# A change to a kernel

A Trainium2 kernel in raw Bass. Each change is traced through the code before it is run; then its result is given, and at the end why.

## The inputs

From the reference program:

~~~python
kernel_name = 'mk_seq_preln_d1_jaxref_r8_da3bb0'
~~~

The reference program's inputs, by name, type and shape:

~~~text
L0_attn_x: float32 [8, 512, 128]
L0_attn_Wq: float32 [128, 128]
L0_attn_bq: float32 [128]
L0_attn_Wk: float32 [128, 128]
L0_attn_bk: float32 [128]
L0_attn_Wv: float32 [128, 128]
L0_attn_bv: float32 [128]
L0_attn_Wo: float32 [128, 128]
L0_attn_bo: float32 [128]
L0_ffn_Wg_s: float32 [256, 128]
L0_ffn_Wu_s: float32 [256, 128]
L0_ffn_Wd_s: float32 [128, 256]
L0_ffn_Wg: float32 [8, 256, 128]
L0_ffn_Wu: float32 [8, 256, 128]
L0_ffn_Wd: float32 [8, 128, 256]
L0_ffn_Wr: float32 [8, 128]
L0_ffn_rb: float32 [8]
~~~

## The kernel

This version passes the check below. Parts that the changes do not touch are left out, as marked.

~~~python
from contextlib import ExitStack
import numpy as np
import concourse.bass as bass
from concourse import mybir
ALU = mybir.AluOpType
ACT = mybir.ActivationFunctionType
AX = mybir.AxisListType
F32 = mybir.dt.float32
F16 = mybir.dt.float16
U32 = mybir.dt.uint32
I32 = mybir.dt.int32
P = 128
ROWS, SEQ, DM = 8, 512, 128
HEADS, DK = 16, 8
GROUPS, PER = 4, 4
TT = SEQ // P
EXP, HID, CH = 9, 256, 2
ROUTED = EXP - 1
PAD = ROUTED + 6
EPS = 1e-5
GRID = 128.0
MAGIC_K, MAGIC_Q = 1.5 * 2.0 ** 15, 2.0 ** 15
KSCALE = 8.0
QSCALE = (GRID / KSCALE) * 30.0 / (np.sqrt(DK) * 2.0 * np.pi)
SIN_SCALE = -float(np.nextafter(np.float32(2.0 * np.pi / GRID), np.float32(0.0)))
PAIRS = HEADS // 2
SUM_ROW, BACK_ROW = 24, 25
def two_halves(hi, lo):
    bits = np.array([lo, hi], np.float16).view(np.float32)
    return float(bits[0])
TWO_MAGIC_Q = two_halves(MAGIC_Q, MAGIC_Q)
TWO_MAGIC_K = two_halves(MAGIC_K, MAGIC_K)
TWO_BACK_K = -two_halves(-MAGIC_K, -MAGIC_K)
XSCALE, WSCALE = 256.0, 64.0
HSCALE = 16.0
UNSCALE = 1.0 / (XSCALE * WSCALE)
DOWN_UNSCALE = 1.0 / (HSCALE * WSCALE)
WCOLS = 2 * HID + CH * DM
TO_WHOLE = 1.5 * 2.0 ** 23
SLOTS = 2 * GROUPS * TT
UNITS = SLOTS // 2
RING = 4
LAG = 4
LAST_SUMS = {0: 14, 2: 15}
TAIL = ROWS * SLOTS
TAIL_SUMS = {0: 14, 1: 15}
S_XT1, S_COPYX1, S_Q, S_SCALEQ, S_K, S_SCALEK, S_V = 1, 2, 3, 4, 8, 9, 11
S_QHI, S_QLO, S_KHI, S_PLACEV, S_KLO, S_KNEG = 5, 6, 10, 13, 16, 17
S_STOREQ, S_LOADQ, S_STOREK, S_LOADK = 7, 12, 18, 22
S_STATS1, S_AGGR1, S_POW1, S_APPLY1, S_ADDBO = 27, 28, 28, 29, 31
S_COPYO, S_OUT, S_RES, S_STATS2, S_AGGR2, S_POW2, S_APPLY2, S_XHI, S_XLO = 3, 6, 7, 8, 9, 9, 11, 14, 15
S_XT2, S_COPYX2, S_ROUTE, S_LOGIT, S_TANH, S_TOP, S_CHOOSE = 16, 17, 19, 20, 20, 21, 22
S_PREFIX, S_DISPATCH, S_SCATTER = 23, 24, 27
E_COPYO, E_OUT, E_RES, E_POW2, E_APPLY2, E_XS = 1, 3, 3, 4, 5, 5
E_XT2, E_COPYX2, E_ROUTE, E_LOGIT, E_TANH, E_TOP = 9, 9, 11, 11, 11, 12
E_TILES = 12
PLACE_AT = {1: 2, 3: 3, 9: 4, 11: 5, 17: 6, 19: 7}
FIRST_SHIFT = 2
PREP_FIRST, PREP_EVERY = 12, 4
ROUTE_GROUPS = [(0, 1), (2, 3), (4, 5), (6,)]
DENSE = 7
GROUP_OF = {j: g for g, rows in enumerate(ROUTE_GROUPS) for j in rows}
GTILES = [2 * TT * len(rows) + ROUTED - 1 for rows in ROUTE_GROUPS]
MAXT = max(GTILES)
MAXN = TT * max(len(rows) for rows in ROUTE_GROUPS)
XT, HR, HB, YR = 5, 5, 8, 6
BATCH = 6
BANKS = 3
def token_tile(g, j, t):
    return MAXN - TT * len(ROUTE_GROUPS[g]) + TT * ROUTE_GROUPS[g].index(j) + t
def scatter_slot(g, k):
    return SLOTS * (ROUTE_GROUPS[g][-1] + 1) + S_SCATTER + k
SCATTERS = [2 * TT * len(rows) for rows in ROUTE_GROUPS]
SHARED, SPARSE, FULL = "shared", "sparse", "full"
def plan():
    shared = [(SLOTS * (j + 1) + S_COPYX2 + 3, (SHARED, j, t, None)) for j in range(ROWS - 1) for t in range(TT)]
    sparse = [(scatter_slot(g, SCATTERS[g]) + 8, (SPARSE, g, i, None)) for g in range(len(ROUTE_GROUPS)) for i in range(GTILES[g])]
    tiles, slots = [], []
    for a in range(SLOTS + 1, TAIL, 2):
        urgent = shared and a >= SLOTS * (shared[0][1][1] + 2) + 24
        queue = shared if urgent else sparse if sparse and sparse[0][0] <= a else shared
        if queue and queue[0][0] <= a:
            tiles.append(queue.pop(0)[1])
            slots.append(a)
    late = [tile for _, tile in shared]
    dense = [(SHARED, DENSE, t, None) for t in range(TT)] + [(FULL, DENSE, t, e) for t in range(TT) for e in range(ROUTED)]
    a = TAIL
    while sparse or late or dense:
        ready = sparse and sparse[0][0] <= a
        other = not ready or (a - TAIL) % 3 == 0
        if late and other:
            tiles.append(late.pop(0))
            slots.append(a)
        elif a >= TAIL + E_TILES and dense and other:
            tiles.append(dense.pop(0))
            slots.append(a)
        elif ready:
            tiles.append(sparse.pop(0)[1])
            slots.append(a)
        a += 1
    return tiles, slots
TILES, GU_SLOT = plan()
NT = len(TILES)
def down_slots():
    out = []
    for a in GU_SLOT:
        a = a + 6
        out.append(max(a, out[-1]) if out else a)
    return out
D_SLOT = down_slots()
HID_SLOT = GU_SLOT
ROUTED_TILES = [i for i, tile in enumerate(TILES) if tile[0] == SPARSE]
RANK = {i: r for r, i in enumerate(ROUTED_TILES)}
D_MAIN = sum(a < TAIL + 2 for a in D_SLOT)
GU_MAIN = sum(a < TAIL + 2 for a in GU_SLOT)
LAST_TILE = {}
for _i, _tile in enumerate(TILES):
    LAST_TILE[_tile[:2]] = _i
END = D_SLOT[-1] + 1
def batches():
    return [(g, a, min(a + BATCH, GTILES[g])) for g in range(len(ROUTE_GROUPS)) for a in range(0, GTILES[g], BATCH)]
BATCHES = batches()
def row_slots():
    out = []
    for r, i in enumerate(ROUTED_TILES):
        g = TILES[i][1]
        a = scatter_slot(g, SCATTERS[g]) + 1
        if r >= XT:
            a = max(a, GU_SLOT[ROUTED_TILES[r - XT]] + 1)
        out.append(max(a, out[-1]) if out else a)
    return out
ROW_SLOT = row_slots()
Y_SLOT = [D_SLOT[i] + 1 for i in ROUTED_TILES]
LAST_RANK = [RANK[LAST_TILE[SPARSE, g]] for g in range(len(ROUTE_GROUPS))]
def gather_slots():
    taken = {scatter_slot(g, k) for g in range(len(ROUTE_GROUPS)) for k in range(SCATTERS[g])}
    out = []
    for g in range(len(ROUTE_GROUPS)):
        a, mine = Y_SLOT[LAST_RANK[g]] + 6, []
        while len(mine) < SCATTERS[g]:
            if a not in taken:
                mine.append(a)
                taken.add(a)
            a += 1
        out.append(mine)
    return out
GATHER_SLOT = gather_slots()
GATHERS_BEFORE = [sum(SCATTERS[:g]) for g in range(len(ROUTE_GROUPS))]
def combine_slot(g, row):
    last = GATHER_SLOT[g][2 * TT * (row + 1) - 1]
    return max(last + 3, D_SLOT[-1] + 1) if g == len(ROUTE_GROUPS) - 1 else last + 8
END = max(END, combine_slot(len(ROUTE_GROUPS) - 1, 0) + 3)
HI_ACT = [i for i, a in enumerate(HID_SLOT) if a >= TAIL + 2]
_gathering = {a for slots in GATHER_SLOT for a in slots}
LO_DVE = [i for i in HI_ACT if HID_SLOT[i] + 1 in _gathering or HID_SLOT[i] >= GATHER_SLOT[-1][0]]
HI_DVE = [i for i in range(NT) if i not in HI_ACT]
LO_POOL = [i for i in range(NT) if i not in LO_DVE]
LO_SLOT = [a + 1 if i in HI_ACT else a for i, a in enumerate(HID_SLOT)]
def at(slots):
    found = {}
    for i, a in enumerate(slots):
        found.setdefault(a, []).append(i)
    return found
GU_AT, D_AT, HID_AT, LO_AT = at(GU_SLOT), at(D_SLOT), at(HID_SLOT), at(LO_SLOT)
ROWS_AT, Y_AT = at(ROW_SLOT), at(Y_SLOT)
BATCH_AT = at([GU_SLOT[TILES.index((SPARSE, g, first, None))] - 1 for g, first, _ in BATCHES])
for _j in range(ROWS - 1):
    assert _j + 2 >= ROWS or GU_SLOT[LAST_TILE[SHARED, _j]] < SLOTS * (_j + 3) + S_XT2
def scatters_at(a):
    return [(g, k // (2 * TT), k // 2 % TT, k % 2) for g in range(len(ROUTE_GROUPS))
            for k in [a - scatter_slot(g, 0)] if 0 <= k < SCATTERS[g]]
def gathers_at(a):
    return [(g, k // (2 * TT), k // 2 % TT, k % 2) for g in range(len(ROUTE_GROUPS))
            for k, slot in enumerate(GATHER_SLOT[g]) if slot == a]
def combines_at(a):
    return [(g, row) for g, rows in enumerate(ROUTE_GROUPS) for row in range(len(rows)) if combine_slot(g, row) == a]
def combined_rows(g, row):
    return sum(len(rows) for rows in ROUTE_GROUPS[:g]) + row + 1
def prep_at(a):
    e, off = divmod(a - PREP_FIRST, PREP_EVERY)
    return e if 0 <= e < EXP and off == 0 else None
def sine_attention_moe_kernel(nc, x, wq, bq, wk, bk, wv, bv, wo, bo, wgu, wd, wr, rb, ident, out):
    with ExitStack() as ctx:
        def sb(name, shape, dt=F32):
            return ctx.enter_context(nc.sbuf_tensor(name, shape, dt))
        def ps(name, shape):
            return ctx.enter_context(nc.psum_tensor(name, shape, F32))
        def sem(name):
            return ctx.enter_context(nc.semaphore(name))
        def sems(name, n):
            return [sem(f"{name}{i}") for i in range(n)]
        def dram(name, shape, dt):
            return nc.dram_tensor(name, shape, dt, kind="Internal").ap()
        score = [ps(f"score{i}", [P, 2, SEQ]) for i in range(2)]
        o_ps, g_ps, d_ps, r_ps = (ps(n, [P, SEQ]) for n in ("o_ps", "g_ps", "d_ps", "r_ps"))
        g_banks = [g_ps[:, :], score[0][:, 0, :], score[0][:, 1, :]]
        d_banks = [d_ps[:, :], score[1][:, 0, :], score[1][:, 1, :]]
        x_all = sb("x_all", [P, ROWS * TT * DM])
        keys = [sb(f"keys{i}", [P, PAIRS, SEQ], F16) for i in range(2)]
# ... lines 200 to 231 left out
        y_sb = [sb(f"y_sb{i}", [P, DM]) for i in range(YR)]
        y_back = sb("y_back", [P, MAXN * 2, DM])
        stage = [y_back[:, :, :].rearrange("p t n -> p (t n)")[:, i * WCOLS:(i + 1) * WCOLS] for i in range(2)]
        zeros = sb("zeros", [P, 2 * DM], F16)
        logit, tanh_z = sb("logit", [P, TT, ROUTED]), sb("tanh_z", [P, TT, ROUTED])
# ... lines 237 to 239 left out
        weight = [sb(f"weight{i}", [P, MAXN, ROUTED]) for i in range(2)]
        place = [[sb(f"place{i}{c}", [P, MAXN], U32) for c in "ab"] for i in range(len(ROUTE_GROUPS))]
        share = [[sb(f"share{i}{c}", [P, MAXN]) for c in "ab"] for i in range(len(ROUTE_GROUPS))]
        expert = [sb(f"expert{i}", [P, MAXT], I32) for i in range(len(ROUTE_GROUPS))]
        spread, whole = sb("spread", [P, ROUTED]), sb("whole", [P, ROUTED])
        scan = [sb(f"scan{i}", [P, 2 * ROUTED]) for i in range(4)]
        before = sb("before", [P, ROUTED])
# ... lines 247 to 253 left out
        x_sorted = [dram(f"x_sorted{i}", (MAXT * P, 2 * DM), F16) for i in range(2)]
        y_sorted = [dram(f"y_sorted{i}", (MAXT * P, DM), F32) for i in range(2)]
        ld_x0, ld_x1, ld_x, ld_id, ld_qk, ld_wv, ld_small, ld_wo, ld_r = (
            sem(n) for n in ("ld_x0", "ld_x1", "ld_x", "ld_id", "ld_qk", "ld_wv", "ld_small", "ld_wo", "ld_r"))
        zeroed, lanes, consts, table_step = sem("zeroed"), sem("lanes"), sem("consts"), sem("table_step")
        magic_step, magic_rows, bias_ready = sem("magic_step"), sem("magic_rows"), sem("bias_ready")
        staged, w_hi_ready, w_split = sems("staged", 2), sem("w_hi_ready"), sem("w_split")
        stats_done, mv_done, var_ready, rstd_ready = (
            sems(n, 2) for n in ("stats_done", "mv_done", "var_ready", "rstd_ready"))
        xn_ready, xs_ready, x_hi_ready, pack_ready = (sem(n) for n in ("xn_ready", "xs_ready", "x_hi_ready", "pack_ready"))
        res_ready = sem("res_ready")
        xt1_done, xt_ready = sem("xt1_done"), sem("xt_ready")
        q_done, k_done, v_done = sem("q_done"), sem("k_done"), sem("v_done")
        qf_ready, kf_ready, v_ready = sem("qf_ready"), sem("kf_ready"), sem("v_ready")
        q_hi_ready, k_hi_ready = sem("q_hi_ready"), sem("k_hi_ready")
        q_split, k_split, k_negated = sem("q_split"), sem("k_split"), sem("k_negated")
        q_stored, k_stored = sem("q_stored"), sem("k_stored")
        puts_clear, puts_ready, put_done = sem("puts_clear"), sem("puts_ready"), sem("put_done")
        q_placed, k_placed, q_loaded, k_loaded = sem("q_placed"), sem("k_placed"), sem("q_loaded"), sem("k_loaded")
        scored, sined, summed = sem("scored"), sem("sined"), sem("summed")
        o_ready, y_done, x1_done = sem("o_ready"), sem("y_done"), sem("x1_done")
        xt2_done, x2t_ready = sem("xt2_done"), sem("x2t_ready")
        r_done, logit_ready, tanh_ready = sem("r_done"), sem("logit_ready"), sem("tanh_ready")
        top_step, mask_ready, weight_ready = sem("top_step"), sem("mask_ready"), sem("weight_ready")
        ranked, pos_ready, place_step, places_ready, experts_ready, shares_ready = (
            sem(n) for n in ("ranked", "pos_ready", "place_step", "places_ready", "experts_ready", "shares_ready"))
        cleared, scattered, gathered = sem("cleared"), sem("scattered"), sems("gathered", 2)
        xt_loaded, y_stored = sems("xt_loaded", XT), sems("y_stored", YR)
        gu_done, gate_ready, hid_ready, hi_by_dve, hi_by_act, lo_by_pool, lo_by_dve, down_done, d_read = (
            sem(n) for n in ("gu_done", "gate_ready", "hid_ready", "hi_by_dve", "hi_by_act", "lo_by_pool", "lo_by_dve", "down_done", "d_read"))
        half_summed, combined, out_stored = sem("half_summed"), sem("combined"), sem("out_stored")
        def x_row(b):
            return x_all[:, b * TT * DM:(b + 1) * TT * DM]
        def x_tile(b, t):
            return x_all[:, (b * TT + t) * DM:(b * TT + t + 1) * DM]
        block = ctx.enter_context(nc.Block())
        def gu_bank(i):
            return g_banks[i % BANKS] if i >= GU_MAIN else g_ps[:, :]
        def d_bank(i):
            return (d_banks[i % BANKS] if i >= D_MAIN else d_ps[:, :])[:, 0:DM]
        def weights_of(e, first, end):
            at = (ROUTED if e == 0 else e - 1) * 2 * WCOLS
            return w_all[:, at + first:at + end]
        def wait_hi(engine, i):
            if i in HI_ACT:
                engine.wait_ge(hi_by_act, HI_ACT.index(i) + 1)
            else:
                engine.wait_ge(hi_by_dve, HI_DVE.index(i) + 1)
        def wait_lo(engine, i):
            if i in LO_DVE:
                engine.wait_ge(lo_by_dve, LO_DVE.index(i) + 1)
            else:
                engine.wait_ge(lo_by_pool, LO_POOL.index(i) + 1)
        def scattered_by(g):
            return 16 * (GATHERS_BEFORE[g] + SCATTERS[g])
        @block.sync
        def _(sync):
            x_tiles = x.rearrange("b (t p) d -> p b t d", p=P)
            out_rows = out.rearrange("b (t p) d -> p b t d", p=P)
            def load_x(b, loaded):
                sync.dma_start(x_row(b).rearrange("p (t d) -> p t d", t=TT), x_tiles[:, b]).then_inc(loaded, 16)
            def store_k(n):
                sync.wait_ge(k_split, n + 1)
                sync.dma_start(k_three[:, 0:2], k_parts[:, :, :]).then_inc(k_stored, 16)
                sync.dma_start(k_three[:, 2:3], k_parts[:, 0:1, :]).then_inc(k_stored, 16)
                sync.wait_ge(k_negated, n)
                sync.dma_start(k_four[:, 0:2], k_minus[:, :, :]).then_inc(k_stored, 16)
                sync.dma_start(k_four[:, 2:4], k_minus[:, :, :]).then_inc(k_stored, 16)
            def store_q(n):
                sync.wait_ge(q_split, n + 1)
                hi, lo = (q_parts[:, i:i + 1, :] for i in range(2))
                sync.dma_start(q_four[:, 0:2], hi.broadcast_to([P, 2, SEQ])).then_inc(q_stored, 16)
                sync.dma_start(q_four[:, 2:4], lo.broadcast_to([P, 2, SEQ])).then_inc(q_stored, 16)
                sync.dma_start(q_three[:, 0:2], hi.broadcast_to([P, 2, SEQ])).then_inc(q_stored, 16)
                sync.dma_start(q_three[:, 2:3], lo).then_inc(q_stored, 16)
            def load_heads(tile, three, four, pairs, loaded):
                for i in range(2):
                    for row, n, store in ((0, 3, three), (32, 4, four)):
                        heads = store.rearrange("(j i d) g t -> i (d g) j t", j=PAIRS, i=2)
                        row += 64 * i
                        sync.dma_start(tile[row:row + DK * n, pairs, :], heads[i][:, pairs, :]).then_inc(loaded, 16)
            def load_queries(n):
                sync.wait_ge(q_stored, 64 * n)
                if n == 1:
                    sync.wait_ge(magic_rows, 2)
                load_heads(queries[n % 2], q_three, q_four, slice(0, PAIRS), q_loaded)
            def load_keys(n):
                sync.wait_ge(k_stored, 64 * n)
                load_heads(keys[n % 2], k_three, k_four, slice(0, PAIRS), k_loaded)
            def stage_weights(e):
                if e >= 2:
                    sync.wait_ge(w_split, e - 1)
                mine = stage[e % 2]
                sync.dma_start(mine[:, 0:2 * HID], wgu[e]).then_inc(staged[e % 2], 16)
                sync.dma_start(mine[:, 2 * HID:].rearrange("p (c n) -> p c n", c=CH),
                               wd[e].rearrange("(c p) n -> p c n", p=P)).then_inc(staged[e % 2], 16)
            def load_rows(r):
                _, g, tile, _ = TILES[ROUTED_TILES[r]]
                sync.wait_ge(scattered, scattered_by(g))
                if r >= XT:
                    sync.wait_ge(gu_done, ROUTED_TILES[r - XT] + 1)
                sync.dma_start_transpose(xt[r % XT][:, :, :], x_sorted[g % 2][tile * P:(tile + 1) * P, :]).then_inc(xt_loaded[r % XT], 16)
            def clear(i):
                sync.wait_ge(zeroed, 1)
                sync.dma_start(x_sorted[i].rearrange("(t p) n -> p t n", p=P),
                               zeros[:, :].unsqueeze(1).broadcast_to([P, MAXT, 2 * DM])).then_inc(cleared, 16)
            def store_y(r):
                i = ROUTED_TILES[r]
                _, g, tile, _ = TILES[i]
                if tile == 0 and g >= 2:
                    for row in range(len(ROUTE_GROUPS[g - 2])):
                        sync.wait_ge(gathered[row], 16 * 2 * TT * (g - 1))
                sync.wait_ge(d_read, i + 1)
                sync.dma_start(y_sorted[g % 2][tile * P:(tile + 1) * P, :], y_sb[r % YR][:, :]).then_inc(y_stored[r % YR], 16)
            def store_row(j, count):
                sync.wait_ge(combined, count)
                sync.dma_start(out_rows[:, j], x_row(j).rearrange("p (t d) -> p t d", t=TT)).then_inc(out_stored, 16)
            def store_last(t):
                sync.wait_ge(d_read, TILES.index((FULL, DENSE, t, ROUTED - 1)) + 1)
                sync.dma_start(out_rows[:, DENSE, t], x_tile(DENSE, t)).then_inc(out_stored, 16)
            load_x(0, ld_x0)
            sync.dma_start(wv_s[:, :], wv).then_inc(ld_wv, 16)
            sync.dma_start(bv_s[:, :], bv.partition_broadcast(P)).then_inc(ld_small, 16)
            sync.dma_start(bo_s[:, :], bo.partition_broadcast(P)).then_inc(ld_small, 16)
            sync.dma_start(rb_s[:, :], rb.partition_broadcast(P)).then_inc(ld_small, 16)
            sync.dma_start(wr_s[:, :], wr).then_inc(ld_r, 16)
            sync.dma_start(wo_s[:, :], wo).then_inc(ld_wo, 16)
            load_x(1, ld_x1)
            for a in range(END + 1):
                b, s = divmod(a, SLOTS)
                ahead = s - FIRST_SHIFT if b == 0 else s
                for r in ROWS_AT.get(a, ()):
                    load_rows(r)
                for r in Y_AT.get(a, ()):
                    store_y(r)
                if s == 2 and b + 2 < ROWS:
                    load_x(b + 2, ld_x)
                if a in (PREP_FIRST - 6, PREP_FIRST - 4):
                    stage_weights((a - PREP_FIRST + 6) // 2)
                if a in (SLOTS + 16, SLOTS + 18):
                    clear((a - SLOTS - 16) // 2)
                if b + 1 < ROWS:
                    if ahead == S_STOREQ:
                        store_q(b + 1)
                    if ahead == S_LOADQ:
                        load_queries(b + 1)
                    if ahead == S_STOREK:
                        store_k(b + 1)
                    if ahead == S_LOADK:
                        load_keys(b + 1)
                e = prep_at(a - 2)
                if e is not None and e + 2 < EXP:
                    stage_weights(e + 2)
                for g, row in combines_at(a - 2):
                    store_row(ROUTE_GROUPS[g][row], combined_rows(g, row))
                for t in range(TT):
                    if D_SLOT[TILES.index((FULL, DENSE, t, ROUTED - 1))] == a:
                        store_last(t)
            sync.wait_ge(out_stored, 16 * (ROWS - 1 + TT))
            sync.wait_ge(q_stored, 64 * (ROWS - 1))
            sync.wait_ge(k_stored, 64 * (ROWS - 1))
            for i in range(YR):
                sync.wait_ge(y_stored[i], 16 * len(range(i, len(ROUTED_TILES), YR)))
        @block.tensor
        def _(pe):
            def xt1(n):
                pe.wait_ge(xn_ready, 2 * n + 2)
                if n == 1 or n == 2:
                    pe.wait_ge(v_ready, n)
                    pe.wait_ge(q_placed, 1)
                if n >= 3:
                    pe.wait_ge(logit_ready, n - 2)
                    pe.wait_ge(pos_ready, sum(rows[-1] <= n - 3 for rows in ROUTE_GROUPS))
                for t in range(TT):
                    mm = pe.transpose(r_ps[:, t * P:(t + 1) * P], xn[:, t, :], id_s[:, :])
                mm.then_inc(xt1_done, 1)
            def project_q(n, bank):
                pe.wait_ge(xt_ready, n + 1)
                pe.matmul(bank, wq_s[:, :], xn_t[:, :], start=True, stop=True).then_inc(q_done, 1)
            def project_k(n, bank):
                if n:
                    pe.wait_ge(qf_ready, n + 1)
                if n >= 2:
                    pe.wait_ge(x1_done, n - 1)
                pe.matmul(bank, wk_s[:, :], xn_t[:, :], start=True, stop=True).then_inc(k_done, 1)
            def project_v(n, bank):
                if n:
                    pe.wait_ge(kf_ready, n + 1)
                for t in range(TT):
                    mm = pe.matmul(bank[:, t * P:(t + 1) * P], xn_t[:, t * P:(t + 1) * P], wv_s[:, :],
                                   start=True, stop=True)
                mm.then_inc(v_done, 1)
            def scores(b, u):
# ... lines 447 to 457 left out
                for i in range(2):
                    rows = slice(64 * i, 64 * i + 64)
                    mm = pe.matmul(score[h][:, i, :], keys[b % 2][rows, 2 * j + h, kt * P:(kt + 1) * P],
                                   queries[b % 2][rows, 2 * j + h, :], start=True, stop=True)
                mm.then_inc(scored, 1)
            def sum_values(b, k):
# ... lines 464 to 474 left out
            def project_out(j):
                pe.wait_ge(o_ready, j + 1)
                if j + 2 < ROWS:
                    pe.wait_ge(qf_ready, j + 3)
                else:
                    pe.wait_ge(logit_ready, j)
                    pe.wait_ge(pos_ready, sum(rows[-1] <= j - 1 for rows in ROUTE_GROUPS))
                for t in range(TT):
                    mm = pe.matmul(r_ps[:, t * P:(t + 1) * P], o_t[:, t * P:(t + 1) * P], wo_s[:, :],
                                   start=True, stop=True)
                mm.then_inc(y_done, 1)
# ... lines 486 to 497 left out
            def route(j):
                pe.wait_ge(x2t_ready, j + 1)
                x_t = x2_t[j % 2]
                for t in range(TT):
                    here = r_ps[:, t * ROUTED:(t + 1) * ROUTED]
                    hi, lo = (x_t[:, half * SEQ + t * P:half * SEQ + (t + 1) * P] for half in range(2))
                    pe.matmul(here, hi, wr_hi[:, :], start=True, stop=False)
                    pe.matmul(here, hi, wr_lo[:, :], start=False, stop=False)
                    pe.matmul(here, lo, wr_hi[:, :], start=False, stop=False)
                    mm = pe.matmul(here, lo, wr_lo[:, :], start=False, stop=True)
                mm.then_inc(r_done, 1)
# ... lines 509 to 523 left out
            def look_up(g, first, end):
                pe.wait_ge(experts_ready, g + 1)
                _, found = nc.values_load_multi_w_load_instructions(
                    expert[g][0:1, first:end], engines=[mybir.EngineType.PE], min_val=0, max_val=(ROUTED - 1) * 2 * WCOLS,
                    skip_runtime_bounds_check_because="tile_experts clamps the table")
                for k, value in enumerate(found):
                    place_of[g, first + k] = value
            def columns(i, first):
                kind, row, t, e = TILES[i]
                if kind == SPARSE:
                    return w_all[:, bass.ds(place_of[row, t] + first, P)]
                return weights_of(e + 1 if kind == FULL else 0, first, first + P)
# ... lines 536 to 572 left out
            def put_heads(bank, hi_place, lo_place, pair, halves):
                pe.matmul(bank, hi_place[:, pair, :], halves[:, 0, :], start=True, stop=False)
                pe.matmul(bank, lo_place[:, pair, :], halves[:, 1, :], start=False, stop=True).then_inc(put_done, 1)
            def put_keys(pair, bank):
                put_heads(bank, put_k_hi, put_k_lo, pair, first_k)
            def put_queries(pair, bank):
                put_heads(bank, put_q_hi, put_q_lo, pair, first_q)
# ... lines 580 to 594 left out
            pe.wait_ge(ld_wo, 16)
            for a in range(END + 1):
                b, s = divmod(a, SLOTS)
                tail = a - TAIL
# ... lines 599 to 644 left out
        def _(act):
            def copy_xt(n):
                act.wait_ge(xt1_done, n + 1)
                if n:
                    act.wait_ge(v_done, n)
                act.activation(xn_t[:, :], r_ps[:, :], ACT.Copy).then_inc(xt_ready, 1)
            def scale_q(n, bank):
                act.wait_ge(q_done, n + 1)
                if n:
                    act.wait_ge(q_split, n)
                act.activation(qf[:, :], bank, ACT.Identity, bias=bqs[:, 0:1], scale=float(QSCALE)).then_inc(qf_ready, 1)
            def scale_k(n, bank):
                act.wait_ge(k_done, n + 1)
                if n:
                    act.wait_ge(k_split, n)
                act.activation(kf[:, :], bank, ACT.Identity, bias=bks[:, 0:1], scale=KSCALE).then_inc(kf_ready, 1)
            def sine(b, u):
                k = u // 2
                act.wait_ge(scored, b * SLOTS + u + 1)
                if b or k >= RING:
                    act.wait_ge(summed, b * UNITS + k - RING + 1)
                act.activation(attn[k % RING][:, 2 * (u % 2):2 * (u % 2) + 2, :], score[u % 2][:, :, :], ACT.Sin,
                               scale=SIN_SCALE).then_inc(sined, 1)
            def copy_o(j):
                act.wait_ge(summed, j * UNITS + UNITS)
                if j:
                    act.wait_ge(y_done, j)
                act.activation(o_t[:, :], o_ps[:, :], ACT.Copy).then_inc(o_ready, 1)
            def copy_x2(j):
                act.wait_ge(xt2_done, j + 1)
                act.activation(x2_t[j % 2][:, :], r_ps[:, :].bitcast(F16), ACT.Copy).then_inc(x2t_ready, 1)
            def tanh_half(j):
                act.wait_ge(logit_ready, j + 1)
                act.activation(tanh_z[:, :, :], logit[:, :, :], ACT.Tanh, scale=0.5).then_inc(tanh_ready, 1)
            def silu(i):
                act.wait_ge(gu_done, i + 1)
                if i >= 2:
                    act.wait_ge(hid_ready, i - 1)
                act.activation(gate[i % 2][:, :], gu_bank(i)[:, 0:HID], ACT.Silu, scale=UNSCALE).then_inc(gate_ready, 1)
            def hidden_hi(i):
                act.wait_ge(hid_ready, i + 1)
                act.wait_ge(down_done, i - HB + 1)
                act.activation(hid_hi[i % HB][:, :], hid[i % HR][:, :], ACT.Copy).then_inc(hi_by_act, 1)
# ... lines 688 to 700 left out
            for pair, bank in enumerate((r_ps[:, :], score[1][:, 1, :])):
                act.wait_ge(put_done, 3 + pair)
                act.activation(queries[0][:, pair, :], bank, ACT.Identity, bias=q_rest[:, 0:1], scale=1.0).then_inc(q_placed, 1)
            for a in range(END + 1):
                b, s = divmod(a, SLOTS)
                tail = a - TAIL
# ... lines 707 to 735 left out
        def _(dve):
            def norm_stats(n, which):
                for t in range(TT):
                    ins = dve.bn_stats(stats[which][:, t, :], x_tile(n, t))
                ins.then_inc(stats_done[which], 1)
            def norm_aggr(n, which):
                dve.wait_ge(stats_done[which], n + 1)
                for t in range(TT):
                    ins = dve.bn_aggr(mv[which][:, t, :], stats[which][:, t, :])
                ins.then_inc(mv_done[which], 1)
                dve.wait_ge(mv_done[which], n + 1)
                if which == 0:
                    dve.tensor_scalar(var_eps[0][:, :], mv[0][:, :, 1], EPS, None, ALU.add).then_inc(var_ready[0], 1)
                else:
                    dve.tensor_scalar(var_eps[1][:, :], mv[1][:, :, 1], EPS, 1.0 / XSCALE ** 2, ALU.add, ALU.mult).then_inc(var_ready[1], 1)
            def norm_first(n, tiles):
                dve.wait_ge(rstd_ready[0], n + 1)
                if n:
                    dve.wait_ge(xt1_done, n)
                for t in tiles:
                    ins = dve.tensor_scalar(xn[:, t, :], x_tile(n, t), mv[0][:, t, 0:1], rstd[0][:, t:t + 1], ALU.subtract, ALU.mult)
                ins.then_inc(xn_ready, 1)
            def norm_second(n, tiles):
                dve.wait_ge(rstd_ready[1], n + 1)
                for t in tiles:
                    ins = dve.tensor_scalar(xs[:, t, :], x_tile(n, t), mv[1][:, t, 0:1], rstd[1][:, t:t + 1], ALU.subtract, ALU.mult)
                ins.then_inc(xs_ready, 1)
            def place_v(n, bank):
                dve.wait_ge(v_done, n + 1)
                for t in range(TT):
                    src = bank[:, t * P:(t + 1) * P].rearrange("p (a j d) -> p a j d", a=PER, j=GROUPS)
                    bias = bv_s[:, :].rearrange("p (a j d) -> p a j d", a=PER, j=GROUPS)
                    base = vals[n % 2][:, t, :]
                    dst = bass.AP(base.tensor, base.offset, [base.ap[0], [32, PER], [PER * 32 + DK, GROUPS], [1, DK]])
                    ins = dve.tensor_tensor(dst, src, bias, ALU.add)
                ins.then_inc(v_ready, 1)
            def q_hi(n):
                dve.wait_ge(qf_ready, n + 1)
                if n >= 2:
                    dve.wait_ge(q_stored, 64 * (n - 1))
                halves = q_parts if n else first_q
                dve.tensor_copy(halves[:, 0, :], qf[:, :]).then_inc(q_hi_ready, 1)
            def q_lo(n):
                dve.wait_ge(q_hi_ready, n + 1)
                halves = q_parts if n else first_q
                dve.tensor_tensor(halves[:, 1, :], qf[:, :], halves[:, 0, :], ALU.subtract).then_inc(q_split, 1)
            def k_hi(n):
                dve.wait_ge(kf_ready, n + 1)
                if n >= 2:
                    dve.wait_ge(k_stored, 64 * (n - 1))
                halves = k_parts if n else first_k
                dve.tensor_copy(halves[:, 0, :], kf[:, :]).then_inc(k_hi_ready, 1)
            def k_lo(n):
                dve.wait_ge(k_hi_ready, n + 1)
                halves = k_parts if n else first_k
                dve.tensor_tensor(halves[:, 1, :], kf[:, :], halves[:, 0, :], ALU.subtract).then_inc(k_split, 1)
            def k_neg(n):
                dve.wait_ge(k_split, n + 1)
                dve.tensor_scalar(k_minus[:, :, :], k_parts[:, :, :], -1.0, None, ALU.mult).then_inc(k_negated, 1)
            def put(matrix, first, step, n, skip, sign):
                flat = matrix.rearrange("p j m -> p (j m)")
                dst = bass.AP(flat.tensor, flat.offset + first, [flat.ap[0], [64, HEADS], [step, DK], [skip, n]])
                src = id_s[:, :].rearrange("p (h d) -> p h d", d=DK).unsqueeze(3).broadcast_to([P, HEADS, DK, n])
                return dve.tensor_scalar(dst, src, sign, None, ALU.mult)
            def place_keys(pair, bank):
                dve.wait_ge(put_done, 1 + pair if pair < 2 else 2 * pair + 1)
                dve.tensor_scalar(keys[0][:, pair, :], bank, k_rest[:, 0:1], None, ALU.add).then_inc(k_placed, 1)
            def place_queries(pair, bank):
                dve.wait_ge(put_done, 2 * pair + 2)
                dve.tensor_scalar(queries[0][:, pair, :], bank, q_rest[:, 0:1], None, ALU.add).then_inc(q_placed, 1)
            def magic_queries(par):
                dve.memset(queries[par][:, :, :].rearrange("p h t -> p (h t)").bitcast(F32), TWO_MAGIC_Q).then_inc(magic_rows, 1)
            def magic_keys(par):
                dve.tensor_copy(keys[par][:, :, :].rearrange("p h t -> p (h t)").bitcast(F32),
                                magic[:, 0:1].broadcast_to([P, PAIRS * SEQ // 2])).then_inc(magic_rows, 1)
            def split_weights(e):
                dve.wait_ge(w_hi_ready, e + 1)
                dve.scalar_tensor_tensor(out=weights_of(e, WCOLS, 2 * WCOLS), in0=stage[e % 2], scalar=WSCALE, in1=weights_of(e, 0, WCOLS),
                                         op0=ALU.mult, op1=ALU.subtract).then_inc(w_split, 1)
            def residual(j):
                dve.wait_ge(y_done, j + 1)
                dve.wait_ge(res_ready, j + 1)
                dve.tensor_tensor(x_row(j), r_ps[:, :], x_row(j), ALU.add).then_inc(x1_done, 1)
                dve.wait_ge(x1_done, j + 1)
            def pack_hi(j):
                dve.wait_ge(xs_ready, 2 * j + 2)
                if j == 0:
                    dve.wait_ge(consts, 3)
                if j >= 4:
                    dve.wait_ge(scattered, scattered_by(GROUP_OF[j - 4]))
                    dve.wait_ge(xt2_done, j - 3)
                dve.tensor_copy(x_pack[j % 4][:, :, 0:DM], xs[:, :, :]).then_inc(x_hi_ready, 1)
            def pack_lo(j):
                dve.wait_ge(x_hi_ready, j + 1)
                mine = x_pack[j % 4]
                dve.tensor_tensor(mine[:, :, DM:2 * DM], xs[:, :, :], mine[:, :, 0:DM], ALU.subtract).then_inc(pack_ready, 1)
            def logits(j):
                dve.wait_ge(r_done, j + 1)
                bias = rb_s[:, :].unsqueeze(1).broadcast_to([P, TT, ROUTED])
                dve.scalar_tensor_tensor(out=logit[:, :, :], in0=r_ps[:, 0:TT * ROUTED].rearrange("p (t e) -> p t e", t=TT),
                                         scalar=UNSCALE, in1=bias, op0=ALU.mult, op1=ALU.add).then_inc(logit_ready, 1)
            def top_two(j):
                step = 4 * j
                dve.wait_ge(tanh_ready, j + 1)
                dve.tensor_scalar(prob[:, :, 0:ROUTED], tanh_z[:, :, :], 0.5 * DOWN_UNSCALE, 0.5 * DOWN_UNSCALE, ALU.mult, ALU.add).then_inc(top_step, 1)
                dve.wait_ge(top_step, step + 1)
                for t in range(TT):
                    ins = dve.max(top8[:, t, :], prob[:, t, 0:ROUTED])
                ins.then_inc(top_step, 1)
                dve.wait_ge(top_step, step + 2)
                dve.tensor_copy(wanted[:, :, 0:2], top8[:, :, 0:2]).then_inc(top_step, 1)
            def choose(j):
                g = GROUP_OF.get(j, len(ROUTE_GROUPS))
                t0 = token_tile(g, j, 0) if j in GROUP_OF else 0
                step = 4 * j
# ... lines 851 to 855 left out
                if j in GROUP_OF:
                    dve.tensor_scalar(mask[g % 2][:, t0:t0 + TT, :], rest[:, :, 0:ROUTED], -1.5, None, ALU.is_lt).then_inc(mask_ready, 1)
                dve.scalar_tensor_tensor(out=weight[g % 2][:, t0:t0 + TT, :], in0=rest[:, :, 0:ROUTED], scalar=-1.5,
                                         in1=prob[:, :, 0:ROUTED], op0=ALU.is_lt, op1=ALU.mult).then_inc(weight_ready, 1)
            def settle(g, k):
                dve.wait_ge(place_step, 13 * g + k)
            def parts(g):
# ... lines 863 to 866 left out
                settle(g, 1)
                dve.tensor_scalar(whole[:, :], spread[:, :], TO_WHOLE, None, ALU.add).then_inc(place_step, 1)
                settle(g, 2)
                dve.tensor_scalar(scan[0][:, ROUTED:], whole[:, :], TO_WHOLE, None, ALU.subtract).then_inc(place_step, 1)
                settle(g, 3)
                for k in range(3):
# ... lines 873 to 879 left out
            def places(g):
                tiles = slice(token_tile(g, ROUTE_GROUPS[g][0], 0), MAXN)
                dve.wait_ge(pos_ready, g + 1)
                dve.scalar_tensor_tensor(out=chosen[:, tiles, :], in0=pos[:, tiles, :], scalar=1.0, in1=mask[g % 2][:, tiles, :],
                                         op0=ALU.add, op1=ALU.mult).then_inc(place_step, 1)
                settle(g, 8)
                dve.tensor_reduce(far[:, tiles], chosen[:, tiles, :], AX.X, ALU.max)
                dve.tensor_reduce(both[:, tiles], chosen[:, tiles, :], AX.X, ALU.add).then_inc(place_step, 1)
                settle(g, 9)
                dve.scalar_tensor_tensor(out=place[g][0][:, tiles], in0=both[:, tiles], scalar=-1.0, in1=far[:, tiles],
                                         op0=ALU.add, op1=ALU.subtract)
                dve.tensor_scalar(place[g][1][:, tiles], far[:, tiles], -1.0, None, ALU.add).then_inc(places_ready, 1)
            def tile_experts(g):
                nt = GTILES[g]
                ends = scan[3][0:1, ROUTED:].unsqueeze(1).broadcast_to([1, nt, ROUTED])
                dve.tensor_tensor(started[0:1, 0:nt, :], ends, tile_no[0:1, 0:nt].unsqueeze(2).broadcast_to([1, nt, ROUTED]), ALU.is_le).then_inc(place_step, 1)
                settle(g, 10)
                dve.tensor_reduce(passed[0:1, 0:nt], started[0:1, 0:nt, :], AX.X, ALU.add).then_inc(place_step, 1)
                settle(g, 11)
                dve.tensor_scalar(expert[g][0:1, 0:nt], passed[0:1, 0:nt], float(ROUTED - 1), float(2 * WCOLS), ALU.min, ALU.mult).then_inc(experts_ready, 1)
            def shares(g):
                t0 = token_tile(g, ROUTE_GROUPS[g][0], 0)
                tiles, n = slice(t0, MAXN), MAXN - t0
                w = weight[g % 2][:, tiles, :]
                dve.tensor_tensor(is_far[:, tiles, :], chosen[:, tiles, :], far[:, tiles].unsqueeze(2).broadcast_to([P, n, ROUTED]), ALU.is_equal).then_inc(place_step, 1)
                settle(g, 12)
                dve.tensor_tensor(far_w[:, tiles, :], is_far[:, tiles, :], w, ALU.mult).then_inc(place_step, 1)
                settle(g, 13)
                dve.tensor_tensor(near_w[:, tiles, :], w, far_w[:, tiles, :], ALU.subtract).then_inc(shares_ready, 1)
                dve.tensor_reduce(share[g][1][:, tiles], far_w[:, tiles, :], AX.X, ALU.add)
                dve.wait_ge(shares_ready, 2 * g + 1)
                dve.tensor_reduce(share[g][0][:, tiles], near_w[:, tiles, :], AX.X, ALU.add).then_inc(shares_ready, 1)
            def hidden(i):
                dve.wait_ge(gate_ready, i + 1)
                if i >= HR:
                    wait_lo(dve, i - HR)
                dve.scalar_tensor_tensor(out=hid[i % HR][:, :], in0=gu_bank(i)[:, HID:2 * HID], scalar=UNSCALE * HSCALE, in1=gate[i % 2][:, :],
                                         op0=ALU.mult, op1=ALU.mult).then_inc(hid_ready, 1)
                if i in HI_ACT:
                    return
                dve.wait_ge(hid_ready, i + 1)
                if i >= HB:
                    dve.wait_ge(down_done, i - HB + 1)
                dve.tensor_copy(hid_hi[i % HB][:, :], hid[i % HR][:, :]).then_inc(hi_by_dve, 1)
            def hidden_lo(i):
                wait_hi(dve, i)
                dve.tensor_tensor(hid_lo[i % HB][:, :], hid[i % HR][:, :], hid_hi[i % HB][:, :], ALU.subtract).then_inc(lo_by_dve, 1)
            def read_down(i):
                kind, row, t, e = TILES[i]
                dve.wait_ge(down_done, i + 1)
                here = d_bank(i)
                if kind == SPARSE:
                    r = RANK[i]
                    if r >= YR:
                        dve.wait_ge(y_stored[r % YR], 16 * (r // YR))
                    dve.tensor_copy(y_sb[r % YR][:, :], here).then_inc(d_read, 1)
                    return
                if kind == FULL:
                    dve.wait_ge(weight_ready, ROWS)
                    dve.wait_ge(d_read, TILES.index((FULL, row, t, e - 1) if e else (SHARED, row, t, None)) + 1)
                    scale = weight[len(ROUTE_GROUPS) % 2][:, t, e:e + 1]
                else:
                    dve.wait_ge(x1_done, row + 1)
                    scale = DOWN_UNSCALE
                dve.scalar_tensor_tensor(out=x_tile(row, t), in0=here, scalar=scale, in1=x_tile(row, t), op0=ALU.mult, op1=ALU.add).then_inc(d_read, 1)
            def combine(g, row, c):
                j = ROUTE_GROUPS[g][row]
                if c == 0:
                    dve.wait_ge(gathered[row], 16 * 2 * TT * (g + 1))
                    dve.wait_ge(d_read, LAST_TILE[SHARED, j] + 1)
                    dve.wait_ge(shares_ready, 2 * g + 2)
                else:
                    dve.wait_ge(half_summed, combined_rows(g, row))
                for t in range(TT):
                    tile = token_tile(g, j, t)
                    ins = dve.scalar_tensor_tensor(out=x_tile(j, t), in0=y_back[:, row * 2 * TT + 2 * t + c, :], scalar=share[g][c][:, tile:tile + 1],
                                                   in1=x_tile(j, t), op0=ALU.mult, op1=ALU.add)
                ins.then_inc(combined if c else half_summed, 1)
            for matrix in (put_k_hi, put_k_lo, put_q_hi, put_q_lo):
                dve.memset(matrix.rearrange("p j m -> p (j m)").bitcast(F32), 0.0).then_inc(puts_clear, 1)
            dve.wait_ge(ld_x0, 16)
            norm_stats(0, 0)
            norm_aggr(0, 0)
            dve.wait_ge(ld_id, 16)
            dve.tensor_tensor(magic_sum[:, :], id_s[:, SUM_ROW:SUM_ROW + 1], id_s[:, 64 + SUM_ROW:64 + SUM_ROW + 1], ALU.add)
            dve.tensor_tensor(magic_back[:, :], id_s[:, BACK_ROW:BACK_ROW + 1], id_s[:, 64 + BACK_ROW:64 + BACK_ROW + 1], ALU.add).then_inc(magic_step, 1)
            dve.wait_ge(magic_step, 1)
            dve.tensor_tensor(q_rest[:, :], magic_sum[:, :], magic_back[:, :], ALU.add)
            dve.tensor_tensor(k_rest[:, :], magic_sum[:, :], magic_back[:, :], ALU.subtract)
            dve.tensor_scalar(two_back[:, :], magic_back[:, :], TWO_BACK_K, None, ALU.mult).then_inc(magic_step, 1)
            norm_first(0, (0, 1))
            norm_first(0, (2, 3))
            dve.wait_ge(magic_step, 2)
            dve.tensor_scalar(q_rest[:, :], q_rest[:, :], MAGIC_Q, None, ALU.mult)
            dve.tensor_scalar(k_rest[:, :], k_rest[:, :], MAGIC_K, None, ALU.mult)
            dve.scalar_tensor_tensor(out=magic[:, :], in0=magic_sum[:, :], scalar=TWO_MAGIC_K, in1=two_back[:, :],
                                     op0=ALU.mult, op1=ALU.subtract).then_inc(magic_step, 1)
            dve.wait_ge(puts_clear, 4)
            put(put_k_hi, 0, 3, 2, 2, 1.0)
            put(put_k_hi, 32, 4, 2, 2, -1.0)
            put(put_k_lo, 1, 3, 1, 1, 1.0)
            put(put_k_lo, 33, 4, 2, 2, -1.0)
            put(put_q_hi, 0, 3, 2, 1, 1.0)
            put(put_q_hi, 32, 4, 2, 1, 1.0)
            put(put_q_lo, 2, 3, 1, 1, 1.0)
            put(put_q_lo, 34, 4, 2, 1, 1.0).then_inc(puts_ready, 1)
            dve.wait_ge(magic_step, 3)
            k_hi(0)
            k_lo(0)
            q_hi(0)
            q_lo(0)
            place_keys(0, g_ps[:, :])
            place_keys(1, d_ps[:, :])
            dve.wait_ge(ld_small, 48)
            dve.wait_ge(consts, 1)
            place_v(0, score[1][:, 0, :])
            for a in range(END + 1):
                b, s = divmod(a, SLOTS)
                tail = a - TAIL
# ... lines 999 to 1076 left out
                    norm_second(ROWS - 1, (2, 3))
                if tail == E_XS:
                    pack_hi(ROWS - 1)
                    pack_lo(ROWS - 1)
                if tail == E_LOGIT:
                    logits(ROWS - 1)
                if tail == E_TOP:
                    top_two(ROWS - 1)
                    choose(ROWS - 1)
                e = prep_at(a - 1)
                if e is not None:
                    split_weights(e)
                for g, row in combines_at(a):
                    combine(g, row, 0)
                for g, row in combines_at(a - 1):
                    combine(g, row, 1)
        @block.gpsimd
        def _(pool):
            def inv_sqrt(n, which):
                pool.wait_ge(var_ready[which], n + 1)
                pool.tensor_tensor(rstd[which][:, :], var_eps[which][:, :], minus_half[:, :], ALU.pow).then_inc(rstd_ready[which], 1)
            def add_bo(n):
                pool.wait_ge(xn_ready, 2 * n + 2)
                row = x_row(n).rearrange("p (t d) -> p t d", t=TT)
                pool.tensor_tensor(row, row, bo_s[:, :].unsqueeze(1).broadcast_to([P, TT, DM]), ALU.add).then_inc(res_ready, 1)
            def weights_hi(e):
                pool.wait_ge(staged[e % 2], 32 * (e // 2 + 1))
                pool.tensor_scalar(weights_of(e, 0, WCOLS), stage[e % 2], WSCALE, 1.0, ALU.mult, ALU.mult).then_inc(w_hi_ready, 1)
            def hidden_lo(i):
                wait_hi(pool, i)
                pool.tensor_tensor(hid_lo[i % HB][:, :], hid[i % HR][:, :], hid_hi[i % HB][:, :], ALU.subtract).then_inc(lo_by_pool, 1)
            def scatter(g, row, t, c):
                j = ROUTE_GROUPS[g][row]
                tile = token_tile(g, j, t)
                if (row, t, c) == (0, 0, 0):
                    pool.wait_ge(places_ready, g + 1)
                    pool.wait_ge(cleared, 32)
                pool.indirect_dma_start(out=x_sorted[g % 2], out_offset=bass.IndirectOffsetOnAxis(ap=place[g][c][:, tile:tile + 1], axis=0),
                                        in_=x_pack[j % 4][:, t, :], in_offset=None).then_inc(scattered, 16)
            def gather(g, row, t, c):
                j = ROUTE_GROUPS[g][row]
                tile = token_tile(g, j, t)
                if (row, t, c) == (0, 0, 0):
                    for i in range(YR):
                        pool.wait_ge(y_stored[i], 16 * len(range(i, LAST_RANK[g] + 1, YR)))
                    if g:
                        pool.wait_ge(combined, combined_rows(g - 1, len(ROUTE_GROUPS[g - 1]) - 1))
                pool.indirect_dma_start(out=y_back[:, row * 2 * TT + 2 * t + c, :], out_offset=None, in_=y_sorted[g % 2],
                                        in_offset=bass.IndirectOffsetOnAxis(ap=place[g][c][:, tile:tile + 1], axis=0)).then_inc(gathered[row], 16)
            pool.memset(minus_half[:, :], -0.5)
            pool.memset(vals[0][:, :, :], 0.0)
            pool.memset(vals[1][:, :, :], 0.0).then_inc(consts, 1)
            pool.wait_ge(consts, 1)
            inv_sqrt(0, 0)
            pool.wait_ge(xn_ready, 2)
            pool.memset(wanted[:, :, :], -1.0)
            pool.memset(prob[:, :, :], -1.0)
            for i in range(2):
                pool.memset(mask[i][:, :, :], 0.0)
            for k in range(4):
                pool.memset(scan[k][:, :], 0.0)
            pool.memset(ones[:, :], 1.0)
            pool.memset(zeros[:, :], 0.0).then_inc(zeroed, 1)
            pool.iota(tile_no[:, :], [[1, MAXT]], base=0, channel_multiplier=0, allow_small_or_imprecise_dtypes=True)
            pool.iota(lane[:, :], [[1, P]], base=0, channel_multiplier=-1, allow_small_or_imprecise_dtypes=True).then_inc(lanes, 1)
            inv_sqrt(1, 0)
            pool.wait_ge(lanes, 1)
            pool.tensor_scalar(upper[:, :], lane[:, :], 0.0, 1.0, ALU.is_gt, ALU.mult)
            pool.wait_ge(ld_id, 16)
            pool.tensor_scalar(id16[:, :], id_s[:, :], 1.0, 1.0, ALU.mult, ALU.mult).then_inc(consts, 1)
            pool.wait_ge(ld_r, 16)
            pool.tensor_scalar(wr64[:, :], wr_s[:, :], WSCALE, 1.0, ALU.mult, ALU.mult).then_inc(table_step, 1)
            pool.wait_ge(table_step, 1)
            pool.tensor_scalar(wr_hi[:, :], wr64[:, :], 1.0, 1.0, ALU.mult, ALU.mult).then_inc(table_step, 1)
            pool.wait_ge(table_step, 2)
            pool.tensor_tensor(wr_lo[:, :], wr64[:, :], wr_hi[:, :], ALU.subtract).then_inc(consts, 1)
            pool.wait_ge(ld_small, 48)
            add_bo(0)
            add_bo(1)
            for a in range(END + 1):
                b, s = divmod(a, SLOTS)
                for i in LO_AT.get(a, ()):
                    if i in LO_POOL:
                        hidden_lo(i)
                if 1 <= b < ROWS and s == S_POW2:
                    inv_sqrt(b - 1, 1)
                if a - TAIL == E_POW2:
                    inv_sqrt(ROWS - 1, 1)
                if b + 2 < ROWS:
                    if s == S_POW1:
                        inv_sqrt(b + 2, 0)
                    if s == S_ADDBO:
                        add_bo(b + 2)
                e = prep_at(a)
                if e is not None:
                    weights_hi(e)
                for which in scatters_at(a):
# ... lines 1174 to 1176 left out
def kernel(L0_attn_x, L0_attn_Wq, L0_attn_bq, L0_attn_Wk, L0_attn_bk, L0_attn_Wv, L0_attn_bv, L0_attn_Wo, L0_attn_bo,
# ... lines 1178 to 1180 left out
    order = np.arange(DM).reshape(PER, GROUPS, DK).transpose(1, 0, 2).reshape(-1)
    gate = np.concatenate([np.asarray(L0_ffn_Wg_s)[None], np.asarray(L0_ffn_Wg)]).transpose(0, 2, 1)
    up = np.concatenate([np.asarray(L0_ffn_Wu_s)[None], np.asarray(L0_ffn_Wu)]).transpose(0, 2, 1)
    down = np.concatenate([np.asarray(L0_ffn_Wd_s)[None], np.asarray(L0_ffn_Wd)]).transpose(0, 2, 1)
    arrays = {
        "x": np.asarray(L0_attn_x),
# ... lines 1187 to 1196 left out
    args = [nc.dram_tensor(n, a.shape, mybir.dt.from_np(a.dtype), kind="ExternalInput").ap() for n, a in arrays.items()]
    out = nc.dram_tensor("out", (ROWS, SEQ, DM), F32, kind="ExternalOutput").ap()
# ... lines 1199 to 1201 left out
~~~

## The check

Each version is built for the chip and then run in the instruction-level simulator with its race detector on. The run must end, and the outputs must be finite and agree with the reference within bounds. A version can fail by a data race, a semaphore race, a deadlock, NaN or inf, wrong values, a read of memory that it has not written, or a refusal by the build. The simulator fills memory that was never written with NaN and refuses most reads of bytes that still belong to an earlier tile.

## Change 1, to the kernel above

~~~diff
--- before.py
+++ after.py
@@ -57,7 +57,7 @@
 PLACE_AT = {1: 2, 3: 3, 9: 4, 11: 5, 17: 6, 19: 7}
 FIRST_SHIFT = 2
 PREP_FIRST, PREP_EVERY = 12, 4
-ROUTE_GROUPS = [(0, 1), (2, 3), (4, 5), (6,)]
+ROUTE_GROUPS = [(0,), (1, 2), (3, 4), (5, 6)]
 DENSE = 7
 GROUP_OF = {j: g for g, rows in enumerate(ROUTE_GROUPS) for j in rows}
 GTILES = [2 * TT * len(rows) + ROUTED - 1 for rows in ROUTE_GROUPS]
~~~

### Trace

1. The diff has one hunk. `ROUTE_GROUPS` goes from `[(0, 1), (2, 3), (4, 5), (6,)]` to `[(0,), (1, 2), (3, 4), (5, 6)]`. It feeds `GROUP_OF`, `GTILES`, `token_tile`, `scatter_slot`, `plan()`, the gather and combine slots, the alternation `g % 2` of `x_sorted`, `y_sorted`, `mask` and `weight`, and the counts on `scattered`, `gathered`, `combined`, `pos_ready` and `y_stored`.

2. Shapes. `GTILES` becomes [15, 23, 23, 23], `MAXT` stays 23 and `MAXN` stays 8, so no buffer sized by them grows. `place`, `share` and `expert` keep one entry per group, four groups. For g=0, `token_tile` gives 8-4+0+t = 4..7; for two-row groups it gives 0..7. Indices stay in bounds.

3. Schedule. `SLOTS` is 32 and `TAIL` 256. The scatters of g0 occupy slots 59..66, g1 123..138, g2 187..202, g3 251..266. Sparse tiles become ready at 75, 147, 211 and 275. Running `plan()`: row 0 shared at 53..59; g0 sparse at 75..103; row 1 at 105..111; row 2 at 117..123; g1 at 147..183; row 3 (urgent) at 185..191; the rest of g1 at 193..199; row 4 at 201..207; g2 at 211..247; row 5 at 249..255. The assert needs 59<112, 111<144, 123<176, 191<208, 207<240, 255<272: every one holds, so it does not stop the build.

4. Does the earlier first scatter meet an uncleared `x_sorted`? `clear` is issued at slots 48 and 50, and the first scatter of each group has `pool.wait_ge(cleared, 32)`. Both clears are covered.

5. Is `x_pack[j % 4]` overwritten too soon? `pack_hi(4)` waits `scattered_by(0)` = 128; rows 5 and 6 wait `scattered_by(1)` = 16*(8+16) = 384; row 7 waits `scattered_by(2)` = 640. Those scatters end at slots 66, 138 and 202, while the packs come near 174, 206, 238 and 261. Each awaited increment is issued earlier.

6. Is `x_sorted[0]` rewritten by g2 before the g0 loads end? g2 scatters from slot 187 after `places_ready`; the vector engine reaches the g0 `hidden` calls by about slot 103, each behind `gate_ready`, `gu_done` and the transposed load. That chain covers the reuse.

7. What do the `gathered` semaphores count? `gather` ends in `.then_inc(gathered[row], 16)`, where `row` is the index inside the group, and each row has 2*TT = 8 gathers, hence 128. `combine` waits `dve.wait_ge(gathered[row], 16 * 2 * TT * (g + 1))`. That target counts one contribution per group up to g for this index. For `gathered[0]` every group contributes: 128, 256, 384, 512.

8. For `gathered[1]`, g0 = (0,) contributes nothing now. After g1 it stands at 128, after g2 at 256, after g3 at 384. In the passing layout the short group was last, so index 1 had 128, 256, 384 for g = 0, 1, 2, exactly the targets. Now `combine(1, 1, 0)` asks for 256 when g1 alone has supplied 128; `combine(3, 1, 0)` would ask for 512, above the total of 384.

9. Can g2's gathers supply the rest? The first gather of g=2 executes `pool.wait_ge(combined, combined_rows(g - 1, len(ROUTE_GROUPS[g - 1]) - 1))`, which is `combined_rows(1, 1)` = 1+1+1 = 3. `combined` reaches 3 only after `combine(1, 1, 1)`, behind `combine(1, 1, 0)`. So the vector engine waits on g2's gathers and the GpSimd queue waits on that combine: a cycle.

10. Placing it in time: g0's last down slot is 109, its gathers are 116..122 and 139, and `combine_slot(0, 0)` is 147, waiting 128 on `gathered[0]`, which arrives. g1's last `gu` is 199, its gathers are 212..227, `combine(1, 0)` is at 227 (256 on `gathered[0]`, met) and `combine(1, 1)` at 235. The Trainium skill's PSUM page states the vector queue is strict FIFO, so nothing behind that wait runs. g2's gathers lie from slot 274 on.

11. The same undercount is in `store_y` for g=3: it waits 256 on `gathered[0]` and `gathered[1]`, intending only g1's gathers. It comes later than slot 235.

12. Weighing: clears, packs and sorted-buffer reuse remain ordered. The left-out parts of `ranks`, `parts` and `choose` cannot add to `gathered`, whose only printed increment is in `gather`. The wait at slot 235 is unsatisfiable on every schedule, so the forecast is a hang at `combine(1, 1, 0)`.

Verdict before the run: it deadlocks (chance of passing: 2 in 100).

### Result

The version deadlocked.

~~~text
DeadlockException: Deadlock detected!
simulate(): machine quiescent with 13 timeline(s) still parked — deadlock:
  Core 0: DVE waits for PL, PL waits for DVE.
  Core 0: DVE is stuck at I-15048 (EventSemaphore, just before kernel.py:955): gathered1 (Sem178) is 128 and must be >= 256. PL I-16367 (DMACopy, kernel.py:1124) would add 16, but comes 77 instructions after I-16237, where PL is stuck; 15 more instructions would add to it.
  Core 0: PL is stuck at I-16237 (TensorTensor, kernel.py:1107): hi_by_dve (Sem193) is 71 and must be >= 72. DVE I-15069 (TensorCopy, kernel.py:923) would add 1, but comes 16 instructions after I-15048, where DVE is stuck; 11 more instructions would add to it.
  Core 0: PE is stuck at
~~~

## Trying a fix

Step 8 holds: the message's gathered1 at 128, needing 256, is `combine(1, 1, 0)`; PL's hi_by_dve wait at 71 is downstream. Each index must count only groups that have it, in `combine` and `store_y`. `END` likewise covers only row 0 of the last group, omitting `combine_slot(3, 1)`.

~~~diff
--- before.py
+++ after.py
@@ -150,5 +150,5 @@
     last = GATHER_SLOT[g][2 * TT * (row + 1) - 1]
     return max(last + 3, D_SLOT[-1] + 1) if g == len(ROUTE_GROUPS) - 1 else last + 8
-END = max(END, combine_slot(len(ROUTE_GROUPS) - 1, 0) + 3)
+END = max(END, combine_slot(len(ROUTE_GROUPS) - 1, len(ROUTE_GROUPS[-1]) - 1) + 3)
 HI_ACT = [i for i, a in enumerate(HID_SLOT) if a >= TAIL + 2]
 _gathering = {a for slots in GATHER_SLOT for a in slots}
@@ -307,4 +307,6 @@
         def scattered_by(g):
             return 16 * (GATHERS_BEFORE[g] + SCATTERS[g])
+        def gathered_by(g, row):
+            return 16 * 2 * TT * sum(len(rows) > row for rows in ROUTE_GROUPS[:g + 1])
         @block.sync
         def _(sync):
@@ -363,5 +365,5 @@
                 if tile == 0 and g >= 2:
                     for row in range(len(ROUTE_GROUPS[g - 2])):
-                        sync.wait_ge(gathered[row], 16 * 2 * TT * (g - 1))
+                        sync.wait_ge(gathered[row], gathered_by(g - 2, row))
                 sync.wait_ge(d_read, i + 1)
                 sync.dma_start(y_sorted[g % 2][tile * P:(tile + 1) * P, :], y_sb[r % YR][:, :]).then_inc(y_stored[r % YR], 16)
@@ -946,5 +948,5 @@
                 j = ROUTE_GROUPS[g][row]
                 if c == 0:
-                    dve.wait_ge(gathered[row], 16 * 2 * TT * (g + 1))
+                    dve.wait_ge(gathered[row], gathered_by(g, row))
                     dve.wait_ge(d_read, LAST_TILE[SHARED, j] + 1)
                     dve.wait_ge(shares_ready, 2 * g + 2)
~~~

Index 1 now asks for 128, 256 and 384, each supplied without g2 waiting on itself. The last gathers are at 321 to 336, so row 6 combines at 339 and 340 and is stored at 341; the old `END` of 336 dropped all three, the new one is 342. The remaining risk is a left-out line in ranking or choosing that likely assumes a short last group. A pass is more likely than not. Chance of passing: 83 in 100.

The patched version passed the check.

The run confirms the patched version as a whole; it was not run on a chip. It cures the fault: the four groups stay as changed, and no order is added or overlap given up. The `store_y` and `END` hunks were not tested alone, so the run proves neither necessary. The forecast's doubt about left-out ranking and choosing lines was a guess, and no failure came from them.

## Why change 1 failed

The rule comes from the code: a wait's target must not exceed what can be posted before it. In the kernel before the change the short group came last, so every earlier group fed index 1 and `g + 1` was a true count.

`END` rested on the same layout. `range(END + 1)` has to reach the last row's second combine, one slot after `combine_slot`, and its store, two slots after. Row 0 was the last group's only row before the change. Afterwards a program with only the waits mended would have ended its loops without storing row 6, and Sync would have waited on `out_stored` for 176 with 160 posted. That follows from the printed slots; no run showed it alone.

A chip would hang at the first fault too, since the Trainium skill's PSUM page gives VectorE and GpSimd strict FIFO queues.

The trace in hindsight. The cause was reached: step 8's count decided it, and steps 7 and 10 hold.

Step 9 is wrong about where the run stops in "the GpSimd queue waits on that combine": Pool never got to the `combined` wait. It stopped earlier, in a `hidden_lo` that needed a `hi_by_dve` increment queued behind the stuck combine. The cycle through `combined` is sound by the code, but was not the one that formed.

Missed by the trace: the second hang, from an `END` of 336 when `combine_slot(3, 1)` is 339. The deadlock at slot 235 hid it, and the patched version removes it before any run could show it.

Step 11's undercount is an over-wait for group 3, and no hang of its own: its 256 on `gathered[1]` would be met once group 2's gathers land. The patched version lowers it to group 1's 128.

To carry over. When uneven groups are reordered, recount every per-index semaphore target as the sum over the groups that really have that index, and check any loop bound that used row 0 of the last group.
